# A change to a kernel

A Trainium2 kernel in raw Bass. Each change is traced through the code before it is run; then its result is given, and at the end why.

## The inputs

From the reference program:

~~~python
kernel_name = 'mk_prb_d1_jaxref_r8_c7115a'
_drawn_inputs = setup_inputs
def setup_inputs(seed: int=0):
    np.random.seed(seed)
    _w = jnp.asarray
    def _L0_attn_setup():
        import jax, jax.numpy as jnp
        import numpy as np
        D_MODEL = 128
        NUM_HEADS = 16
        D_K = D_MODEL // NUM_HEADS
        ROPE_THETA = 10000.0
        def _apply_rope(t):
            S, dk = (t.shape[-2], t.shape[-1])
            inv_freq = 1.0 / ROPE_THETA ** (jnp.arange(0, dk, 2) / dk)
            angles = jnp.outer(jnp.arange(S), inv_freq)
            cos = jnp.repeat(jnp.cos(angles), 2, axis=-1).astype(t.dtype)
            sin = jnp.repeat(jnp.sin(angles), 2, axis=-1).astype(t.dtype)
            t_even = t[..., 0::2]
            t_odd = t[..., 1::2]
            t_rot = jnp.stack([-t_odd, t_even], axis=-1).reshape(t.shape)
            return t * cos + t_rot * sin
        key = jax.random.key(seed)
        kx, kq, kk, kv, ko = jax.random.split(key, 5)
        B, S = (4, 256)
        std = (2.0 / (D_MODEL + D_MODEL)) ** 0.5
        def w(k):
            return jax.random.truncated_normal(k, -3.0, 3.0, (D_MODEL, D_MODEL), jnp.float32) * std
        return {'x': jax.random.normal(kx, (B, S, D_MODEL), jnp.float32), 'Wq': w(kq), 'Wk': w(kk), 'Wv': w(kv), 'Wo': w(ko)}
    _L0_attn_in = _L0_attn_setup()
    def _L0_ffn_setup():
        import jax, jax.numpy as jnp
        import numpy as np
        B, T, C, E, K, CAP, H = (8, 256, 128, 8, 2, 512, 512)
        key = jax.random.key(seed)
        ks = jax.random.split(key, 6)
        s = 0.02
        return {'x': jax.random.normal(ks[0], (B, T, C), jnp.float32), 'rw1': s * jax.random.normal(ks[1], (C, H), jnp.float32), 'rb1': jnp.zeros((H,), jnp.float32), 'rw2': s * jax.random.normal(ks[2], (H, E), jnp.float32), 'rb2': jnp.zeros((E,), jnp.float32), 'ew1': s * jax.random.normal(ks[3], (E, C, H), jnp.float32), 'eb1': jnp.zeros((E, H), jnp.float32), 'ew2': s * jax.random.normal(ks[4], (E, H, C), jnp.float32), 'eb2': jnp.zeros((E, C), jnp.float32)}
    _L0_ffn_in = _L0_ffn_setup()
    _d = {'L0_attn_x': _L0_attn_in['x'], 'L0_attn_Wq': _L0_attn_in['Wq'], 'L0_attn_Wk': _L0_attn_in['Wk'], 'L0_attn_Wv': _L0_attn_in['Wv'], 'L0_attn_Wo': _L0_attn_in['Wo'], 'L0_ffn_rw1': _L0_ffn_in['rw1'], 'L0_ffn_rb1': _L0_ffn_in['rb1'], 'L0_ffn_rw2': _L0_ffn_in['rw2'], 'L0_ffn_rb2': _L0_ffn_in['rb2'], 'L0_ffn_ew1': _L0_ffn_in['ew1'], 'L0_ffn_eb1': _L0_ffn_in['eb1'], 'L0_ffn_ew2': _L0_ffn_in['ew2'], 'L0_ffn_eb2': _L0_ffn_in['eb2']}
    _x0 = _d['L0_attn_x']
    _d['L0_attn_x'] = jax.random.normal(jax.random.fold_in(jax.random.key(seed), 1), (8, 512, 128), dtype=_x0.dtype)
    del _x0
    return _d
def setup_inputs(seed=0):
    import zlib
    import numpy as np
    out = dict(_drawn_inputs(seed))
    spreads = {'L0_ffn_rb1': (0.0, 0.1),
     'L0_ffn_rb2': (0.0, 0.1),
     'L0_ffn_eb1': (0.0, 0.719),
     'L0_ffn_eb2': (0.0, 0.1)}
    factors = {}
    for name, (base, spread) in spreads.items():
        noise = np.random.default_rng([zlib.crc32(name.encode()), seed]).standard_normal(out[name].shape)
        drawn = base * np.exp(spread * noise) if base else spread * noise
        out[name] = jnp.asarray(drawn.astype(out[name].dtype))
    for name, factor in factors.items():
        out[name] = (out[name] * factor).astype(out[name].dtype)
    return out
~~~

## The kernel

This version passes the check below. Parts that the changes do not touch are left out, as marked.

~~~python
from contextlib import ExitStack
import concourse.bass as bass
from concourse import mybir
F32 = mybir.dt.float32
BF16 = mybir.dt.bfloat16
U32 = mybir.dt.uint32
ALU = mybir.AluOpType
ACT = mybir.ActivationFunctionType
AXX = mybir.AxisListType.X
P = 128
HEADS = 16
PARTS = 3
# ... lines 13 to 16 left out
ROW = 132
TOKEN, FIRST, GAP, SECOND = 128, 129, 130, 131
EXPERT_FROM = 3
def at_least(eng, sem, value):
    if not isinstance(value, int) or value > 0:
        eng.wait_ge(sem, value)
def wait_first(eng, passed, sem, value):
    at_least(eng, sem, value)
    if not isinstance(value, int):
        eng.sem_inc(passed, 1)
def build(nc, x, Wq, Wk, Wv, Wo, rw1, rb1, rw2, rb2, ew1, eb1, ew2, eb2,
          ident_in, cos_in, sin_in, amask_in, tri_in, sel_in, erow_in, token_in, trash_in, zeros_in, out):
    B, S, C = x.shape
    E, _, H = ew1.shape
    CAP = S
    N = B * S
    NT = N // P
    TS = S // P
    HJ = H // P
    DK = C // HEADS
    QUADS = HEADS // 4
    MROW = TERMS * DK
    KROWS = 96
    SCALE = float(DK) ** -0.5
    VW = 32
    TOPS = 13
# ... lines 43 to 49 left out
    AUNITS = [(h, tiles) for h in range(4) for tiles in ([(0, 0), (1, P)], [(2, 0)], [(3, 0)])]
    NA = len(AUNITS)
# ... lines 52 to 54 left out
    slot_rows = nc.dram_tensor("slot_rows", (E * CAP, ROW), F32, kind="Internal").ap()
    ffn_rows = nc.dram_tensor("ffn_rows", (N + CAP, C), F32, kind="Internal").ap()
# ... lines 57 to 63 left out
    with ExitStack() as ctx:
        def sb(name, shape, dt=F32):
            return ctx.enter_context(nc.sbuf_tensor(name, shape, dt))
        def sem(name):
            return ctx.enter_context(nc.semaphore(name))
        banks = [ctx.enter_context(nc.psum_tensor(f"bank{i}", [P, 512], F32)) for i in range(8)]
        bank_a = banks[0:3]
        bank_b = banks[3:5]
        bank_o = banks[5]
        bank_proj = banks[6]
        bank_misc = banks[7]
        ident = sb("ident", [P, P])
        cosT = sb("cosT", [P, S])
        sinT = sb("sinT", [P, S])
        amask = sb("amask", [P, S])
        tri = sb("tri", [P, P])
        ones = sb("ones", [P, P])
# ... lines 81 to 83 left out
        wq = sb("wq", [P, C])
        wk = sb("wk", [P, C])
        wqr = sb("wqr", [P, C])
        wkr = sb("wkr", [P, C])
# ... lines 88 to 95 left out
        xnT = sb("xnT", [P, N])
# ... lines 97 to 106 left out
        hot = [sb(f"hot{k}", [P, NT * E]) for k in range(2)]
        picked = sb("picked", [P, NT * E])
        within = sb("within", [P, NT * E])
        totals = sb("totals", [P, NT * E])
        before = sb("before", [P, NT * E])
# ... lines 112 to 122 left out
        eo = sb("eo", [P, TS * C])
        xv = sb("xv", [P, S])
        rope = sb("rope", [P, 4, S])
# ... lines 126 to 128 left out
        K = sb("K", [P, QUADS, 4, S], BF16)
# ... lines 130 to 133 left out
        vaug = sb("vaug", [P, QUADS, TS, 4, VW])
# ... lines 135 to 137 left out
        rcomp = sb("rcomp", [P, 64])
        rbc = sb("rbc", [P, S])
        zrow = sb("zrow", [P, TS * ROW])
# ... lines 141 to 147 stand in the diff
            xv_loaded v_ready v_copied vaug_ready proj_ready rope_mul rope_sum part1 rest1 part2 part3
            qk_stored a_ready rowmax_done mt_ready negm_ready m_stored scores_ready exp_done probs_masked
            pv_done o_copied d_closed o_closed d_loaded o_loaded rec_ready rec_stored rec_spread rbc_loaded
            on_ready out_ready res_added
            dT_ready dT_copied weighed eh_ready eh_relu eo_ready eo_biased eo_ready_out eo_added weighing
            ffn_added out_stored dve_passed pool_passed""".split():
# ... lines 154 to 162 left out
        def sequences(body, eng):
            for b in range(EXPERT_FROM + 1):
                body(b, b >= EXPERT_FROM)
# ... lines 166 to 177 stand in the diff
        def _(sp):
            xt = x.rearrange("b (t p) c -> p (b t) c", p=P)
            ot = out.rearrange("b (t p) c -> p (b t) c", p=P)
            rest = res[:].rearrange("p (t c) -> p t c", c=C)
            def load_x(b):
                at_least(sp, s["x_loaded"], 16 * b)
                sp.dma_start(rest[:, bass.ds(b * TS, TS), :], xt[:, bass.ds(b * TS, TS), :]).then_inc(s["x_loaded"], 16)
# ... lines 185 to 190 stand in the diff
                for r in range(PARTS):
                    sp.dma_start(dst[:, :, r, :] if w == 0 else dst[:, r, :, :], parts[:, w]).then_inc(s["qk_stored"], 16)
            def load_slot(b, j):
                sp.wait_ge(s["qk_stored"], 96 * b + 96)
                for w, dst in ((0, Q), (1, K)):
                    src = qk_dram[bass.ds((2 * b + w) * P + j * 4 * DK, 4 * DK), :].rearrange("(h d) (t n) -> (d t) h n", d=DK, t=TERMS)
# ... lines 197 to 201 left out
            def store_o(b, j):
                g = QUADS * b + j
                sp.wait_ge(s["o_copied"], g + 1)
                sp.dma_start(o_dram[bass.ds(g * P, P), :], osb[:, j % 2, :]).then_inc(o_stored[j % 2], 16)
            def finish_gather(b):
                for p in range(2):
                    sp.wait_ge(o_stored[p], 16 * (2 * b + 2))
                od = o_dram[bass.ds(b * QUADS * P, QUADS * P), :].rearrange("(h r) n -> h r n", r=VW)
                sp.dma_start(d_dram[bass.ds(b * HEADS, HEADS), :], od[:, DK, :]).then_inc(s["d_closed"], 16)
                sp.dma_start(oc_dram[bass.ds(b * P, P), :].rearrange("(h d) n -> h d n", d=DK), od[:, 0:DK, :]).then_inc(s["o_closed"], 16)
            def finish_loads(b):
                sp.wait_ge(s["d_closed"], 16 * b + 16)
                sp.dma_start(dcomp[:], d_dram[bass.ds(b * HEADS, HEADS), :].rearrange("h (a n) -> (h a) n", n=64)).then_inc(s["d_loaded"], 16)
                sp.wait_ge(s["o_closed"], 16 * b + 16)
                at_least(sp, s["out_ready"], b)
                sp.dma_start(oT[:], oc_dram[bass.ds(b * P, P), :]).then_inc(s["o_loaded"], 16)
            def store_recip(b):
                sp.wait_ge(s["rec_ready"], b + 1)
                sp.dma_start(r_dram[bass.ds(b * HEADS, HEADS), :].rearrange("h (a n) -> (h a) n", n=64), rcomp[:]).then_inc(s["rec_stored"], 16)
            def spread_recip(b):
                sp.wait_ge(s["rec_stored"], 16 * b + 16)
                src = r_dram[bass.ds(b * HEADS, HEADS), :].rearrange("h (o n) -> h o n", o=1).broadcast_to([HEADS, DK, S])
                sp.dma_start(rb_dram[bass.ds(b * P, P), :].rearrange("(h d) n -> h d n", d=DK), src).then_inc(s["rec_spread"], 16)
            def load_recip(b):
                sp.wait_ge(s["rec_spread"], 16 * b + 16)
                at_least(sp, s["on_ready"], b)
                sp.dma_start(rbc[:], rb_dram[bass.ds(b * P, P), :]).then_inc(s["rbc_loaded"], 16)
            def load_xv(b):
                at_least(sp, s["v_ready"], b)
                sp.dma_start(xv[:], xnT[:, bass.ds(b * S, S)]).then_inc(s["xv_loaded"], 16)
            def load_expert(e, i):
                if i == 0:
                    sp.wait_ge(s["scattered"], 16 * 2 * NT)
# ... lines 235 to 237 left out
                sp.dma_start(dsp[:, i], slot_rows[bass.ds(e * CAP, CAP), :].rearrange("(t p) c -> p t c", p=P)).then_inc(ew_loaded[i], 16)
                sp.dma_start(w1s[:, i], ew1.rearrange("e c h -> (e c) h")[bass.ds(e * C, C), :]).then_inc(ew_loaded[i], 16)
                sp.dma_start(w2s[:, i], ew2.rearrange("e h c -> (e h) c")[bass.ds(e * H, H), :].rearrange("(j p) c -> p j c", p=P)).then_inc(ew_loaded[i], 16)
                sp.dma_start(b2s[:, i], eb2[bass.ds(e, 1), :].broadcast_to([P, C])).then_inc(ew_loaded[i], 16)
            def body(b, experts):
                last = is_last(b)
                e = 2 * (b - EXPERT_FROM)
                load_xv(b)
                if begun(b):
                    next_slot(b - 1, 3)
                else:
                    load_slot(b, 3)
                if experts:
                    load_expert(e, 0)
                if not last:
                    store_parts(b + 1, 0)
                if begun(b):
                    store_o(b - 1, 3)
                    finish_gather(b - 1)
                if not last:
                    store_parts(b + 1, 1)
                    next_slot(b, 0)
                if experts:
                    load_expert(e + 1, 1)
                if begun(b):
                    finish_loads(b - 1)
                store_o(b, 0)
                if not last:
                    next_slot(b, 1)
                if begun(b):
                    store_recip(b - 1)
                    spread_recip(b - 1)
                store_o(b, 1)
                if begun(b):
                    load_recip(b - 1)
                if not last:
                    next_slot(b, 2)
                store_o(b, 2)
            def load_ffn(b):
                at_least(sp, s["ffn_added"], b - 1)
                sp.dma_start(ffn[:, b % 2, :].rearrange("p (t c) -> p t c", c=C),
                             ffn_rows[b * S:(b + 1) * S, :].rearrange("(t p) c -> p t c", p=P)).then_inc(ffn_loaded[b % 2], 16)
# ... lines 280 to 286 stand in the diff
                load_slot(0, j)
            sequences(body, sp)
# ... lines 289 to 304 left out
        def _(dve):
            v = nc.vector
            v.memset(w2r[:], 0.0).then_inc(s["w2r_zero"], 1)
            v.memset(zrow[:], 0.0).then_inc(s["zrow_zero"], 1)
            v.memset(nhalf[:], -0.5).then_inc(s["sums_init"], 1)
            def layer_norm(b):
# ... lines 311 to 320 left out
                v.tensor_scalar(vpe[:], mv[:, :, 1], EPS, None, ALU.add).then_inc(s["var_ready"], 1)
# ... lines 322 to 333 left out
            def top_two(b):
                n = TOPS * b
                def next_step(ins, k):
                    ins.then_inc(s["topped"], 1)
                    dve.wait_ge(s["topped"], n + k)
                cols = bass.ds(b * TS * E, TS * E)
                pref = per_expert(erow[:, 0:E], TS)
                dve.wait_ge(s["lg_ready"], b + 1)
                next_step(v.tensor_tensor(grid(lg[0][:]), grid(bank_proj[:, 0:TS * E]), per_expert(b2r[:], TS), ALU.add), 1)
                for k in range(2):
                    cur, i = (lg[0], 1) if k == 0 else (lg[3], 7)
                    next_step(v.tensor_reduce(top[k][:], grid(cur[:]), AXX, ALU.max), i + 1)
                    next_step(v.tensor_tensor(grid(lg[1][:]), grid(cur[:]), wide(top[k][:], TS), ALU.is_equal), i + 2)
                    next_step(v.tensor_tensor(grid(lg[2][:]), grid(lg[1][:]), pref, ALU.mult), i + 3)
                    next_step(v.tensor_reduce(top[2][:], grid(lg[2][:]), AXX, ALU.max), i + 4)
                    next_step(v.tensor_tensor(grid(hot[k][:, cols]), grid(lg[2][:]), wide(top[2][:], TS), ALU.is_equal), i + 5)
                    if k == 0:
                        next_step(v.scalar_tensor_tensor(out=lg[3][:], in0=hot[0][:, cols], scalar=-BIG, in1=lg[0][:],
                                                         op0=ALU.mult, op1=ALU.add), 7)
                next_step(v.tensor_tensor(gap[:, bass.ds(b * TS, TS)], top[1][:], top[0][:], ALU.subtract), TOPS)
            def router(b):
                if not is_last(b):
                    layer_norm(b + 1)
# ... lines 357 to 380 stand in the diff
                    dve.wait_ge(s["rope_mul"], 2 * i + 2)
                    at_least(dve, s["part3"], i - 1)
                    v.tensor_tensor(qk[:, w, :], rope[:, 2 * w, :], rope[:, 2 * w + 1, :], ALU.add).then_inc(s["rope_sum"], 1)
                elif k == 1:
                    dve.wait_ge(s["part1"], i + 1)
                    v.tensor_tensor(qk[:, w, :], qk[:, w, :], parts[:, w, 0, :], ALU.subtract).then_inc(s["rest1"], 1)
                else:
                    dve.wait_ge(s["part2"], i + 1)
                    v.tensor_tensor(parts[:, w, 2, :], qk[:, w, :], parts[:, w, 1, :], ALU.subtract).then_inc(s["part3"], 1)
            def rowmax(b, j, a):
                h, tiles = AUNITS[a]
                g = QUADS * b + j
                bank = bank_a[a % 3]
                if a == 0:
                    at_least(dve, s["mt_ready"], g - 1)
                wait_first(dve, s["dve_passed"], s["a_ready"], NA * g + a + 1)
                for qt, c in tiles:
                    n = P * (qt + 1)
                    v.tensor_tensor_reduce(bank[:, c:c + n], bank[:, c:c + n], amask[:, S - n:S], 1.0, -BIG, ALU.add, ALU.max,
                                           rmax[:, j % 2, 4 * h + qt:4 * h + qt + 1]).then_inc(s["rowmax_done"], 1)
            def neg_max(b, j):
                g = QUADS * b + j
                dve.wait_ge(s["mt_ready"], g + 1)
                at_least(dve, s["m_stored"], 16 * g)
                v.tensor_scalar(negm[:, 0, :], bank_misc[0:16, 0:P], -1.0, None, ALU.mult).then_inc(s["negm_ready"], 1)
                dve.wait_ge(s["negm_ready"], 2 * g + 1)
                v.scalar_tensor_tensor(out=negm[:, 1, :], in0=bank_misc[0:16, 0:P], scalar=-1.0, in1=negm[:, 0, :],
                                       op0=ALU.mult, op1=ALU.subtract).then_inc(s["negm_ready"], 1)
# ... lines 409 to 412 left out
            def finish_norm(b):
                dve.wait_ge(s["o_loaded"], 16 * b + 16)
                dve.wait_ge(s["rbc_loaded"], 16 * b + 16)
                v.tensor_tensor(oT[:], oT[:], rbc[:], ALU.mult).then_inc(s["on_ready"], 1)
            def finish_add(b):
                dve.wait_ge(s["out_ready"], b + 1)
                r = res[:, bass.ds(b * S, S)]
                v.tensor_tensor(r, bank_misc[:], r, ALU.add).then_inc(s["res_added"], 1)
# ... lines 421 to 438 left out
            def expert_out(e, i):
# ... lines 440 to 442 left out
                v.tensor_tensor(eo[:].rearrange(tc, c=C), bank_proj[:].rearrange(tc, c=C),
                                b2s[:, i].rearrange("p (o c) -> p o c", o=1).broadcast_to([P, TS, C]), ALU.add).then_inc(s["eo_biased"], 1)
                dve.wait_ge(s["eo_biased"], e + 1)
                v.tensor_tensor(eo[:].rearrange(tc, c=C), eo[:].rearrange(tc, c=C),
                                ew[4][:, i].rearrange("p (t o) -> p t o", o=1).broadcast_to([P, TS, C]), ALU.mult).then_inc(s["eo_ready_out"], 1)
            def body(b, experts):
                last = is_last(b)
                e = 2 * (b - EXPERT_FROM)
                for j in range(QUADS):
                    for a in range(NA):
                        if j < 2:
                            rowmax(b, j + 2, a)
                        elif not last:
                            rowmax(b + 1, j - 2, a)
                        if a == 2 and j < 3:
                            neg_max(b, j + 1)
                        elif a == 2 and not last:
                            neg_max(b + 1, 0)
                        if j == 0 and not last:
                            if a in (1, 3, 7, 9):
                                i = (1, 3, 7, 9).index(a)
                                ropes(b + 1, i // 2, i % 2)
                            if a in (4, 6, 8):
                                split(b + 1, 0, a // 2 - 2)
                            if a in (9, 11):
                                split(b + 1, 1, (a - 9) // 2)
                        if j == 1 and a == 1 and not last:
                            split(b + 1, 1, 2)
                        if begun(b):
                            if (j, a) == (2, 1):
                                finish_recip(b - 1)
                            if (j, a) == (3, 7):
                                finish_norm(b - 1)
                            if (j, a) == (3, 11):
                                finish_add(b - 1)
                        if experts:
                            if (j, a) == (1, 7):
                                weigh(e, 0)
                            if (j, a) == (2, 3):
                                expert_out(e, 0)
                            if (j, a) == (2, 7):
# ... lines 484 to 502 stand in the diff
            step(v.tensor_tensor(xrow[:, :, SECOND], small[0][:], small[2][:], ALU.mult))
            step(v.tensor_tensor(xrow[:, :, GAP], small[2][:], xrow[:, :, SECOND], ALU.subtract))
            dve.wait_ge(s["counts_copied"], 1)
            for e in range(E):
                ins = v.tensor_tensor_scan(grid(before[:])[:, :, e], grid(totals[:])[:, :, e], zrow[:, 0:NT], 0.0, ALU.add, ALU.add)
            step(ins)
            step(v.tensor_tensor(before[:], before[:], totals[:], ALU.subtract))
            step(v.tensor_tensor(before[:], before[:], within[:], ALU.add))
            for k in range(2):
                step(v.tensor_tensor(within[:], before[:], hot[k][:], ALU.mult))
                step(v.tensor_reduce(small[3][:], grid(within[:]), AXX, ALU.add))
                step(v.tensor_tensor(grid(totals[:]), grid(hot[k][:]), base, ALU.mult))
                first = xrow[:, :, FIRST] if k == 0 else small[4][:]
                step(v.tensor_reduce(first, grid(totals[:]), AXX, ALU.add))
                step(v.tensor_scalar(small[5][:], small[3][:], float(CAP), FAR_SLOT, ALU.is_gt, ALU.mult))
# ... lines 518 to 528 stand in the diff
                if b == B - 1:
                    finish_norm(b)
                    finish_add(b)
# ... lines 532 to 534 left out
                v.tensor_tensor(r, r, ffn[:, b % 2, :], ALU.add).then_inc(s["ffn_added"], 1)
        @block.gpsimd
        def _(pool):
            p = nc.gpsimd
            def keep_xn(b):
                pool.wait_ge(s["var_ready"], 3 * b + 3)
                at_least(pool, s["xn_ready"], b)
                p.tensor_tensor(rstd[:], vpe[:], nhalf[:], ALU.pow).then_inc(s["rstd_ready"], 1)
                pool.wait_ge(s["xn_ready"], b + 1)
# ... lines 544 to 550 stand in the diff
                    pool.wait_ge(s["slots_ready"], 1)
                    pool.wait_ge(s["slots_zeroed"], 16 * E)
                    pool.wait_ge(s["rows_ready"], 16)
                k, t = SCATTERS[i]
                p.indirect_dma_start(slot_rows, bass.IndirectOffsetOnAxis(ap=slot[:, k, t:t + 1], axis=0),
                                     xrow[:, t, :], None, bounds_check=E * CAP - 1, oob_is_err=False).then_inc(s["scattered"], 16)
# ... lines 557 to 561 left out
            def expert_back(e, i):
                pool.wait_ge(s["ffn_zeroed"], 16 * (B + 1))
                pool.wait_ge(s["eo_ready_out"], e + 1)
                wait_first(pool, s["pool_passed"], s["eo_added"], 16 * TS * e)
                for t in range(TS):
                    p.indirect_dma_start(ffn_rows, bass.IndirectOffsetOnAxis(ap=back[:, i, t:t + 1], axis=0),
                                         eo[:, t * C:(t + 1) * C], None, bounds_check=N + CAP - 1, oob_is_err=True,
                                         compute_op=ALU.add).then_inc(s["eo_added"], 16)
            def body(b, experts):
                e = 2 * (b - EXPERT_FROM)
                for j in range(QUADS):
                    g = QUADS * b + j
                    for u, unit in enumerate(UNITS):
                        n = NU * g + u
                        wait_first(pool, s["pool_passed"], s["exp_done"], n + 1)
                        tile, pattern = diagonal(probs[:, j % 2, u * 512:(u + 1) * 512], unit)
                        p.affine_select(out=tile, in_=tile, compare_op=ALU.is_ge, fill=0.0, base=0, pattern=pattern,
                                        channel_multiplier=-1).then_inc(s["probs_masked"], 1)
                        if u == 8:
                            at_least(pool, s["pv_done"], QUADS * (b - 1) + j + 1)
                            wait_first(pool, s["pool_passed"], s["v_copied"], b + 1)
                            p.tensor_scalar(vaug[:, j, :, :, 0:DK], vstage[:, :, 4 * j:4 * j + 4, :], 1.0, 0.0,
                                            ALU.mult, ALU.add).then_inc(s["vaug_ready"], 1)
                        if isinstance(b, int) and b < EXPERT_FROM:
                            for i in range(len(SCATTERS) * n // SPREAD, len(SCATTERS) * (n + 1) // SPREAD):
                                scatter(i)
                        if experts and (j, u) == (2, 5):
# ... lines 589 to 595 stand in the diff
            a = nc.scalar
            act.dma_start(ident[:], ident_in).then_inc(s["ident_loaded"], 16)
            act.dma_start(bias_rows[0:HJ, :], rb1.rearrange("(j p) -> j p", p=P)).then_inc(s["bias_loaded"], 16)
            act.dma_start(bias_rows[HJ:, :], eb1.rearrange("e (j p) -> (e j) p", p=P)).then_inc(s["bias_loaded"], 16)
            act.dma_start(w1r, rw1).then_inc(s["router_loaded"], 16)
            act.wait_ge(s["w2r_zero"], 1)
            act.dma_start(w2r[:, :, 0:E], rw2.rearrange("(j p) e -> p j e", p=P)).then_inc(s["router_loaded"], 16)
            act.dma_start(b2r[:], rb2.rearrange("(o e) -> o e", o=1).broadcast_to([P, E])).then_inc(s["router_loaded"], 16)
            act.dma_start(sel[:], sel_in).then_inc(s["router_loaded"], 16)
            for dst, src in ((wq, Wq), (wk, Wk), (wv, Wv), (wo, Wo), (cosT, cos_in), (sinT, sin_in), (amask, amask_in)):
                act.dma_start(dst[:], src).then_inc(s["attn_loaded"], 16)
# ... lines 607 to 619 stand in the diff
            act.wait_ge(s["biases_ready"], 1)
            a.copy(biases[:], bank_misc[:, 0:HJ * (E + 1)]).then_inc(s["biases_copied"], 1)
            copy_xnT(0)
            act.wait_ge(s["biases_copied"], 1)
            def router(b):
                for h in range(HJ):
                    act.wait_ge(s["hid_ready"], HJ * b + h + 1)
                    if h == 0:
                        at_least(act, s["lgT_ready"], b)
                    a.activation(hid[:, h, :], bank_b[h % 2][:], ACT.Relu, bias=biases[:, h:h + 1]).then_inc(s["hid_relu"], 1)
                if not is_last(b):
                    copy_xnT(b + 1)
# ... lines 632 to 638 stand in the diff
                    act.wait_ge(s["rope_sum"], i + 1)
                    at_least(act, s["qk_stored"], 96 * b)
                    a.copy(parts[:, w, 0, :], qk[:, w, :]).then_inc(s["part1"], 1)
                else:
                    act.wait_ge(s["rest1"], i + 1)
                    a.copy(parts[:, w, 1, :], qk[:, w, :]).then_inc(s["part2"], 1)
            def evict_o(b, j):
                act.wait_ge(s["pv_done"], QUADS * b + j + 1)
                at_least(act, o_stored[j % 2], 16 * (2 * b + j // 2))
                a.copy(osb[:, j % 2, :], bank_o[:]).then_inc(s["o_copied"], 1)
            def store_max(b, j):
                g = QUADS * b + j
                act.wait_ge(s["negm_ready"], 2 * g + 2)
                act.dma_start(m_dram[bass.ds(g * 16, 16), :], negm[:].rearrange("p k q -> p (k q)")).then_inc(s["m_stored"], 16)
            def load_max(b, j):
# ... lines 654 to 656 left out
                act.dma_start(Q[MROW:MROW + 2, j].rearrange("p h (t q) -> p (h t) q", q=P),
                              m_dram[bass.ds(g * 16, 16), :].rearrange("a (k q) -> k a q", k=2)).then_inc(m_loaded[j], 16)
            def turn_rows(e):
                act.wait_ge(s["dT_ready"], e + 1)
                at_least(act, s["eh_ready"], HJ * e)
                a.copy(dspT[:], bank_misc[:]).then_inc(s["dT_copied"], 1)
            def relu(e, h):
# ... lines 664 to 666 left out
                a.activation(hid[:, h, :], (bank_proj, bank_misc)[h % 2][:], ACT.Relu,
                             bias=biases[:, bass.ds(HJ * e + HJ + h, 1)]).then_inc(s["eh_relu"], 1)
            def body(b, experts):
                last = is_last(b)
                e = 2 * (b - EXPERT_FROM)
                for j in range(QUADS):
                    g = QUADS * b + j
                    for u in range(NU):
# ... lines 675 to 690 left out
                        if j == 0 and u == 7:
                            act.wait_ge(s["v_ready"], b + 1)
                            at_least(act, s["vaug_ready"], QUADS * b)
                            a.copy(vstage[:].rearrange("p t h d -> p (t h d)"), bank_misc[:]).then_inc(s["v_copied"], 1)
# ... lines 695 to 701 left out
                        if u == 8:
                            if j > 0:
# ... lines 704 to 720 stand in the diff
            evict_o(B - 1, 3)
        @block.tensor
        def _(pe):
            t = nc.tensor
            def turn_xn(b):
                pe.wait_ge(s["xn_ready"], b + 1)
                at_least(pe, s["xnT_copied"], b)
                for i in range(TS):
                    ins = t.transpose(bank_a[0][:, i * P:(i + 1) * P], xn[:, i, :], ident[:])
                ins.then_inc(s["xnT_ready"], 1)
            def sum_logits(b):
                pe.wait_ge(s["lgT_copied"], b + 1)
                at_least(pe, s["topped"], TOPS * b)
                for i in range(TS):
                    ins = t.matmul(bank_proj[:, i * E:(i + 1) * E], lgT[:, i * P:(i + 1) * P], sel[:], start=True, stop=True)
                ins.then_inc(s["lg_ready"], 1)
            def router(b):
                for h in range(HJ):
                    if h == 0:
                        pe.wait_ge(s["xnT_copied"], b + 1)
                    at_least(pe, s["hid_relu"], HJ * b + h - 1)
                    t.matmul(bank_b[h % 2][:], w1r[:, h * P:(h + 1) * P], xnT[:, bass.ds(b * S, S)], start=True, stop=True).then_inc(s["hid_ready"], 1)
                    if h == 1 and begun(b):
                        sum_logits(b - 1)
                if not is_last(b):
                    turn_xn(b + 1)
                pe.wait_ge(s["hid_relu"], HJ * b + HJ)
                at_least(pe, s["lgT_copied"], b)
                for h in range(HJ):
                    ins = t.matmul(bank_o[32 * h:32 * h + 32, :], w2r[:, h, :], hid[:, h, :], start=True, stop=True)
                ins.then_inc(s["lgT_ready"], 1)
            pe.wait_ge(s["ident_loaded"], 16)
            pe.wait_ge(s["bias_loaded"], 32)
# ... lines 754 to 765 stand in the diff
                for i in range(TS):
                    ins = t.matmul(bank_misc[:, i * P:(i + 1) * P], xv[:, i * P:(i + 1) * P], wv[:], start=True, stop=True)
                ins.then_inc(s["v_ready"], 1)
            def scores_a(b, j, a):
                h, tiles = AUNITS[a]
                g = QUADS * b + j
                before_it = 16 * g + 4 * (a // 3) + (0, 2, 3)[a % 3]
                at_least(pe, s["rowmax_done"], before_it - 4 + (2, 1, 1)[a % 3])
                if a == 0:
                    pe.wait_ge(slot_loaded[j], 48 * (b + 1))
                for qt, c in tiles:
                    ins = t.matmul(bank_a[a % 3][:, c:c + P * (qt + 1)], Q[0:KROWS, j, h, qt * P:(qt + 1) * P],
                                   K[0:KROWS, j, h, 0:P * (qt + 1)], start=True, stop=True)
                ins.then_inc(s["a_ready"], 1)
            def turn_max(b, j):
                g = QUADS * b + j
                pe.wait_ge(s["rowmax_done"], 16 * (g + 1))
                if j == 2:
                    pe.wait_ge(s["v_copied"], b + 1)
                if j == 1:
                    at_least(pe, s["res_added"], b - 1)
                t.transpose(bank_misc[0:16, 0:P], rmax[:, j % 2, :], ident[:]).then_inc(s["mt_ready"], 1)
# ... lines 788 to 820 left out
            def expert_hidden(e, i, h, maxima):
# ... lines 822 to 828 left out
                t.matmul((bank_proj, bank_misc)[h % 2][:], w1s[:, i, h * P:(h + 1) * P], dspT[:], start=True, stop=True).then_inc(s["eh_ready"], 1)
# ... lines 830 to 837 left out
            def body(b, experts):
                last = is_last(b)
                e = 2 * (b - EXPERT_FROM)
                for j in range(QUADS):
                    done = 0
                    turned = QUADS * b + j + 2
                    for u in range(NU):
# ... lines 845 to 854 left out
                        if u == 1:
# ... lines 856 to 859 left out
                            elif not last:
                                turn_max(b + 1, 0)
                        for _ in range(A_BESIDE[u]):
                            if j < 2:
                                scores_a(b, j + 2, done)
                            elif not last:
                                scores_a(b + 1, j - 2, done)
# ... lines 867 to 875 left out
                                weigh_v(b - 1, 3, u // 2)
                        if j == 3 and u == 9 and begun(b):
# ... lines 878 to 900 stand in the diff
            pe.wait_ge(s["res_added"], B - 1)
            project_o(B - 1, QUADS * B)
def constants(B, S, DK, E, CAP):
    import numpy as np
    f = np.float32
    N = B * S
# ... lines 907 to 917 left out
    erow = np.concatenate([E - np.arange(E), CAP * np.arange(E)]).astype(f)
    token = (q[:, None] + P * np.arange(N // P)[None, :]).astype(f)
    return {
        "ident": np.eye(P, dtype=f),
        "cosT": np.ascontiguousarray(np.tile(cos.T, (HEADS, 1))),
        "sinT": np.ascontiguousarray(np.tile(sin.T, (HEADS, 1))),
# ... lines 924 to 933 left out
def kernel(**inputs):
# ... lines 935 to 939 left out
    B, S, C = inputs["L0_attn_x"].shape
    E = inputs["L0_ffn_ew1"].shape[0]
# ... lines 942 to 951 left out
~~~

## The check

Each version is built for the chip and then run in the instruction-level simulator with its race detector on. The run must end, and the outputs must be finite and agree with the reference within bounds. A version can fail by a data race, a semaphore race, a deadlock, NaN or inf, wrong values, a read of memory that it has not written, or a refusal by the build. The simulator fills memory that was never written with NaN and refuses most reads of bytes that still belong to an earlier tile. The race detector takes semaphore waits and drains, with what follows from them, as order. Queue order serves between TensorE's matmuls and transposes, except in the row-tile case below; on another engine it does not order a compute instruction's write after an earlier compute instruction's read, whatever the distance. It also counts as data races, when nothing orders them, two engines on one PSUM bank and 32-partition quadrant, reads included; two matmuls from different row tiles of one tiling mode into one bank and quadrant; and two Pool instructions in which different Q7 cores both read or both write the same 16 partitions, the cores being counted from each operand's start partition. A wait on an engine's compute instruction covers its earlier compute instructions. Most reads of SBUF or PSUM bytes last written under another tensor's name are refused, padding included.

## Change 1, to the kernel above

~~~diff
--- before.py
+++ after.py
@@ -141,7 +141,7 @@
         ffn = rope
         s = {}
         for name in """ident_loaded bias_loaded router_loaded route_loaded attn_loaded x_loaded w2r_zero zrow_zero
-            sums_init init_done rotated
+            sums_init init_done ones_set rotated
             var_ready rstd_ready xn_ready xn_kept xnT_ready xnT_copied hid_ready hid_relu lgT_ready lgT_copied
             lg_ready topped biases_ready biases_copied picked_ready counts_ready counts_copied gap_exp
             route slots_ready rows_ready slots_zeroed ffn_zeroed scattered
@@ -166,12 +166,6 @@
             with eng.Fori(EXPERT_FROM + 1, B - 1) as b:
                 body(b, True)
             body(B - 1, False)
-        def router_steps(body, eng):
-            body(0)
-            body(1)
-            with eng.Fori(2, B - 1) as b:
-                body(b)
-            body(B - 1)
         def is_last(b):
             return isinstance(b, int) and b == B - 1
         @block.sync
@@ -185,6 +179,13 @@
             load_x(0)
             with sp.Fori(1, B) as b:
                 load_x(b)
+            sp.wait_ge(s["zrow_zero"], 1)
+            with sp.Fori(0, E) as e:
+                sp.dma_start(slot_rows[bass.ds(e * CAP, CAP), :].rearrange("(t p) c -> p t c", p=P),
+                             zrow[:].rearrange("p (t c) -> p t c", c=ROW)).then_inc(s["slots_zeroed"], 16)
+            with sp.Fori(0, B + 1) as b:
+                sp.dma_start(ffn_rows[bass.ds(b * S, S), :].rearrange("(t p) c -> p t c", p=P),
+                             zrow[:, 0:TS * C].rearrange("p (t c) -> p t c", c=C)).then_inc(s["ffn_zeroed"], 16)
             def store_parts(b, w):
                 sp.wait_ge(s["part3"], 2 * b + w + 1)
                 dst = qk_dram[bass.ds((2 * b + w) * P, P), :].rearrange("p (i j n) -> p i j n", i=PARTS, j=PARTS)
@@ -280,7 +281,8 @@
             def store_out(b):
                 sp.wait_ge(s["ffn_added"], b + 1)
                 sp.dma_start(ot[:, b * TS:(b + 1) * TS, :], rest[:, b * TS:(b + 1) * TS, :]).then_inc(s["out_stored"], 16)
-            sp.wait_ge(s["init_done"], 4)
+            sp.wait_ge(s["init_done"], 1)
+            sp.wait_ge(s["ones_set"], 2)
             store_parts(0, 0)
             store_parts(0, 1)
             for j in range(3):
@@ -357,24 +359,21 @@
                 if begun(b):
                     top_two(b - 1)
             layer_norm(0)
+            dve.wait_ge(s["route_loaded"], 16 * 4)
+            dve.wait_ge(s["router_loaded"], 16 * 4)
             v.memset(ones[:], 1.0).then_inc(s["sums_init"], 1)
             v.memset(Q[64:KROWS], 0.0).then_inc(s["init_done"], 1)
-            v.memset(K[64:KROWS], 1.0).then_inc(s["init_done"], 1)
-            v.memset(vaug[:, 0:2], 1.0).then_inc(s["init_done"], 1)
-            v.memset(vaug[:, 2:4], 1.0).then_inc(s["init_done"], 1)
+            router(0)
             dve.wait_ge(s["attn_loaded"], 16 * 7)
             for w, wr in ((wq, wqr), (wk, wkr)):
                 src = w[:].rearrange("p (i k) -> p i k", k=2)
                 dst = wr[:].rearrange("p (i k) -> p i k", k=2)
                 v.tensor_scalar(dst[:, :, 0], src[:, :, 1], -1.0, None, ALU.mult).then_inc(s["rotated"], 1)
                 v.tensor_copy(dst[:, :, 1], src[:, :, 0]).then_inc(s["rotated"], 1)
-            dve.wait_ge(s["route_loaded"], 16 * 4)
-            dve.wait_ge(s["router_loaded"], 16 * 4)
-            router_steps(router, dve)
-            def ropes(b, w, k):
+            def ropes(b, w, k, bank=bank_proj):
                 dve.wait_ge(s["proj_ready"], 4 * b + 2 * w + k + 1)
                 at_least(dve, s["rope_sum"], 2 * (b - 1) + w + 1)
-                v.tensor_tensor(rope[:, 2 * w + k, :], bank_proj[:], (cosT if k == 0 else sinT)[:], ALU.mult).then_inc(s["rope_mul"], 1)
+                v.tensor_tensor(rope[:, 2 * w + k, :], bank[:], (cosT if k == 0 else sinT)[:], ALU.mult).then_inc(s["rope_mul"], 1)
             def split(b, w, k):
                 i = 2 * b + w
                 if k == 0:
@@ -484,19 +483,30 @@
                                 weigh(e + 1, 1)
                             if (j, a) == (3, 3):
                                 expert_out(e + 1, 1)
-            top_two(B - 1)
+            router(1)
             for w in range(2):
                 for k in range(2):
-                    ropes(0, w, k)
-                for k in range(3):
+                    ropes(0, w, k, bank_a[1 + k])
+                split(0, w, 0)
+            for k in range(1, 3):
+                for w in range(2):
                     split(0, w, k)
+            with dve.Fori(2, B - 1) as b:
+                router(b)
+            router(B - 1)
+            for a in range(3):
+                rowmax(0, 0, a)
+            top_two(B - 1)
+            v.tensor_tensor(picked[:], hot[0][:], hot[1][:], ALU.add).then_inc(s["picked_ready"], 1)
+            for a in range(3, NA):
+                rowmax(0, 0, a)
+            neg_max(0, 0)
             count = [0]
             def step(ins):
                 count[0] += 1
                 ins.then_inc(s["route"], 1)
                 dve.wait_ge(s["route"], count[0])
             base = per_expert(erow[:, E:2 * E], NT)
-            v.tensor_tensor(picked[:], hot[0][:], hot[1][:], ALU.add).then_inc(s["picked_ready"], 1)
             dve.wait_ge(s["gap_exp"], 1)
             step(v.tensor_scalar(small[1][:], small[0][:], 1.0, None, ALU.add))
             step(v.reciprocal(small[2][:], small[1][:]))
@@ -518,11 +528,8 @@
                 step(v.scalar_tensor_tensor(out=small[6][:], in0=small[3][:], scalar=-1.0, in1=first, op0=ALU.add, op1=ALU.add))
                 step(v.tensor_tensor(slot[:, k, :], small[6][:], small[5][:], ALU.add))
             v.tensor_copy(small[7][:, 0:1], small[6][:, 0:1]).then_inc(s["slots_ready"], 1)
-            for j in range(2):
-                for a in range(NA):
-                    rowmax(0, j, a)
-                if j == 0:
-                    neg_max(0, 0)
+            for a in range(NA):
+                rowmax(0, 1, a)
             sequences(body, dve)
             finish_recip(B - 1)
             for b in range(B):
@@ -544,7 +551,13 @@
                 p.tensor_copy(xrow[:, bass.ds(b * TS, TS), 0:C], xn[:]).then_inc(s["xn_kept"], 1)
             pool.wait_ge(s["sums_init"], 1)
             keep_xn(0)
-            with pool.Fori(1, B) as b:
+            for b in range(1, 3):
+                pool.wait_ge(s["xn_kept"], b)
+                p.memset(K[64:KROWS, 2 * b - 2:2 * b], 1.0).then_inc(s["ones_set"], 1)
+                pool.wait_ge(s["ones_set"], b)
+                keep_xn(b)
+            p.memset(vaug[:], 1.0).then_inc(s["ones_set"], 1)
+            with pool.Fori(3, B) as b:
                 keep_xn(b)
             def scatter(i):
                 if i == 0:
@@ -589,7 +602,7 @@
                             expert_back(e, 0)
                         if experts and (j, u) == (3, 5):
                             expert_back(e + 1, 1)
-            pool.wait_ge(s["init_done"], 4)
+            pool.wait_ge(s["ones_set"], 3)
             sequences(body, pool)
         @block.scalar
         def _(act):
@@ -607,13 +620,6 @@
             for dst, src in ((tri, tri_in), (erow, erow_in), (trash, trash_in)):
                 act.dma_start(dst[:], src).then_inc(s["route_loaded"], 16)
             act.dma_start(small[7][:], token_in).then_inc(s["route_loaded"], 16)
-            act.wait_ge(s["zrow_zero"], 1)
-            for e in range(E):
-                act.dma_start(slot_rows.rearrange("(e t p) c -> e p t c", p=P, t=TS)[e],
-                              zrow[:].rearrange("p (t c) -> p t c", c=ROW)).then_inc(s["slots_zeroed"], 16)
-            for i in range(B + 1):
-                act.dma_start(ffn_rows.rearrange("(b t p) c -> b p t c", p=P, t=TS)[i],
-                              zrow[:, 0:TS * C].rearrange("p (t c) -> p t c", c=C)).then_inc(s["ffn_zeroed"], 16)
             def copy_xnT(b):
                 act.wait_ge(s["xnT_ready"], b + 1)
                 a.copy(xnT[:, bass.ds(b * S, S)], bank_a[0][:]).then_inc(s["xnT_copied"], 1)
@@ -632,7 +638,6 @@
                 act.wait_ge(s["lgT_ready"], b + 1)
                 at_least(act, s["lg_ready"], b)
                 a.copy(lgT[:], bank_o[:]).then_inc(s["lgT_copied"], 1)
-            router_steps(router, act)
             def part(b, w, k):
                 i = 2 * b + w
                 if k == 0:
@@ -704,17 +709,22 @@
                                 evict_o(b, j - 1)
                             elif begun(b):
                                 evict_o(b - 1, 3)
-            for w in range(2):
-                for k in range(2):
+            router(0)
+            router(1)
+            for k in range(2):
+                for w in range(2):
                     part(0, w, k)
+            with act.Fori(2, B - 1) as b:
+                router(b)
+            router(B - 1)
             act.wait_ge(s["topped"], TOPS * B)
             a.activation(small[0][:], gap[:], ACT.Exp).then_inc(s["gap_exp"], 1)
             act.wait_ge(s["route_loaded"], 16 * 4)
             act.wait_ge(s["xn_kept"], B)
             a.copy(xrow[:, :, TOKEN], small[7][:]).then_inc(s["rows_ready"], 16)
             act.wait_ge(s["counts_ready"], 1)
-            a.copy(within[:], bank_misc[:, 0:NT * E])
-            a.copy(totals[:], bank_misc[:, NT * E:2 * NT * E]).then_inc(s["counts_copied"], 1)
+            a.copy(within[:], bank_proj[:, 0:NT * E])
+            a.copy(totals[:], bank_proj[:, NT * E:2 * NT * E]).then_inc(s["counts_copied"], 1)
             store_max(0, 0)
             load_max(0, 0)
             sequences(body, act)
@@ -754,12 +764,13 @@
             t.transpose(bank_misc[:, 0:HJ * (E + 1)], bias_rows[:], ident[0:HJ * (E + 1), 0:HJ * (E + 1)]).then_inc(s["biases_ready"], 1)
             turn_xn(0)
             pe.wait_ge(s["router_loaded"], 16 * 4)
-            router_steps(router, pe)
-            def project(b, w, k):
-                at_least(pe, s["rope_mul"], 4 * b + 2 * w + k)
+            router(0)
+            router(1)
+            def project(b, w, k, bank=bank_proj, banks=1):
+                at_least(pe, s["rope_mul"], 4 * b + 2 * w + k + 1 - banks)
                 if w == 0 and k == 0:
                     at_least(pe, s["eo_biased"], 2 * (b - 1 - EXPERT_FROM))
-                t.matmul(bank_proj[:], ((wq, wqr), (wk, wkr))[w][k][:], xnT[:, bass.ds(b * S, S)], start=True, stop=True).then_inc(s["proj_ready"], 1)
+                t.matmul(bank[:], ((wq, wqr), (wk, wkr))[w][k][:], xnT[:, bass.ds(b * S, S)], start=True, stop=True).then_inc(s["proj_ready"], 1)
             def project_v(b):
                 pe.wait_ge(s["xv_loaded"], 16 * b + 16)
                 pe.wait_ge(s["negm_ready"], 2 * (QUADS * b + 2))
@@ -878,23 +889,29 @@
                             project_o(b - 1, QUADS * (b + 1) + (0 if last else 1))
             pe.wait_ge(s["attn_loaded"], 16 * 7)
             pe.wait_ge(s["rotated"], 4)
+            for i in range(4):
+                project(0, i // 2, i % 2, bank_a[1 + i % 2], 2)
+            with pe.Fori(2, B - 1) as b:
+                router(b)
+            router(B - 1)
+            pe.wait_ge(s["xnT_copied"], B)
+            pe.wait_ge(s["rope_mul"], 4)
+            for a in range(3):
+                scores_a(0, 0, a)
             sum_logits(B - 1)
-            pe.wait_ge(s["topped"], TOPS * (B - 1) + 1)
-            for i in range(4):
-                project(0, i // 2, i % 2)
+            for a in range(3, NA):
+                scores_a(0, 0, a)
+                if a == 6:
+                    pe.wait_ge(s["route_loaded"], 16 * 4)
+                    pe.wait_ge(s["sums_init"], 2)
+                    pe.wait_ge(s["picked_ready"], 1)
+                    t.matmul(bank_proj[:, 0:NT * E], tri[:], picked[:], start=True, stop=True)
+                    t.matmul(bank_proj[:, NT * E:2 * NT * E], ones[:], picked[:], start=True, stop=True).then_inc(s["counts_ready"], 1)
             pe.wait_ge(s["biases_copied"], 1)
-            pe.wait_ge(s["route_loaded"], 16 * 4)
-            pe.wait_ge(s["sums_init"], 2)
-            pe.wait_ge(s["picked_ready"], 1)
-            t.matmul(bank_misc[:, 0:NT * E], tri[:], picked[:], start=True, stop=True)
-            t.matmul(bank_misc[:, NT * E:2 * NT * E], ones[:], picked[:], start=True, stop=True).then_inc(s["counts_ready"], 1)
-            pe.wait_ge(s["xnT_copied"], B)
-            for j in range(2):
-                for a in range(NA):
-                    scores_a(0, j, a)
-                if j == 0:
-                    pe.wait_ge(s["counts_copied"], 1)
-                    turn_max(0, 0)
+            turn_max(0, 0)
+            for a in range(NA):
+                scores_a(0, 1, a)
+            pe.wait_ge(s["counts_copied"], 1)
             sequences(body, pe)
             for kt in range(TS):
                 weigh_v(B - 1, 3, kt)
~~~

### Trace

1. The hunks, in order.
 - The names gain `ones_set`, and `router_steps` goes.
 - SP takes over zeroing `slot_rows` and `ffn_rows` from ACT. Its later wait becomes `init_done` 1 plus `ones_set` 2.
 - DVE keeps only the memset of Q rows 64 to 95. The route and router waits move up, and `router(0)` precedes the rotation of wq and wk. `ropes` gains a bank.
 - DVE's tail is reordered: router(1), ropes and splits for b=0 out of bank_a[1..2], routers 2..B-1, three rowmax units, top_two(B-1), picked, the other rowmax units, neg_max(0,0), the slot arithmetic, rowmax(0,1).
 - Pool sets the ones of K in halves and of vaug between keep_xn calls.
 - ACT splits its routers around `part`, and the counts are read from bank_proj.
 - PE is reordered to match, with the counts matmuls in bank_proj.

2. Sizes: B=8, S=512, TS=4, NT=32, E=8, H=512, HJ=4, NA=12. Two counts blocks of NT*E=256 fp32 make 512, exactly one bank, so bank_proj holds them.

3. Zeroing. Does zrow exist before SP reads it? `sp.wait_ge(s["zrow_zero"], 1)` follows DVE's memset. For e=0, 3 and 7, rows e*512 to e*512+511 are written, TS*P=512. For b=0..8, ffn_rows ends at 9*512=4608=N+CAP. The totals 128 and 144 are what Pool awaits (`16 * E`, `16 * (B + 1)`). The Trainium skill warns that only a full DMA count proves that data landed; the printed waits take the full totals. Closed.

4. Pool's K memsets. The operand starts at partition 64, so counting from the start gives core 0 partitions 64 to 79, while keep_xn, starting at 0, gives those to core 4. Can the two overlap? Before the memset, `pool.wait_ge(s["xn_kept"], b)`: b=1 needs keep_xn(0) done, b=2 keep_xn(1). After it, `pool.wait_ge(s["ones_set"], b)` holds back keep_xn(b). The vaug memset covers 128 partitions from 0, the same core split as its neighbours. Each side is fenced. The Trainium skill says consecutive Pool instructions are no barrier between Q7 cores, and these waits supply it.

5. Who may touch K, Q and vaug before the ones land? SP's load_slot writes Q and K after `init_done` 1 and `ones_set` 2, so both K halves (quads 0-1 and 2-3) and Q are set. Count 2 cannot come from vaug, whose increment is third. PE reads these rows after slot_loaded, hence after that wait. vaug's 0:DK columns are written by Pool after `ones_set` 3, and vaug_ready, being later on Pool, covers the memset. DVE now supplies only one init_done increment, and both printed waits for 4 were changed.

6. Startup progress. PE router(0) needs xn_ready 2 for turn_xn(1), and DVE router(0) runs layer_norm(1). PE router(1) needs xn_ready 3, from DVE router(1)'s layer_norm(2), after the rotation, which needs only attn_loaded, a run of ACT DMAs issued early. The inner lines of layer_norm are left out. Pool keep_xn(1) waits only for its own first K memset besides DVE counts. top_two(0) in DVE router(1) needs lg_ready 1, which PE gives in router(1) at h=1 after ACT's lgT_copied 1. No cycle.

7. Projection for b=0. i=0,1,2,3 write bank_a[1],[2],[1],[2], with rope_mul limits -1, 0, 1, 2. i=2 reuses bank 1 after the first multiply, i=3 bank 2 after the second. DVE `ropes(0, w, k, bank_a[1 + k])` reads the same banks, waiting for proj_ready 1..4. turn_xn uses only bank_a[0]. cosT and sinT are covered by DVE's attn_loaded 112. Does PE see wqr? It waits for `rotated` 4.

8. Splits. DVE order is (w0,k0), (w1,k0), (w0,k1), (w1,k1), (w0,k2), (w1,k2). ACT order is part(0,0,0), part(0,1,0), part(0,0,1), part(0,1,1). part1 reaches 1 then 2 after rope_sum 1, 2; rest1 1, 2 follow; part2 1, 2; part3 1, 2. Each DVE rewrite of qk waits on part1, whose ACT copy had read it. SP's store_parts(0,0) and (0,1) want part3 1 and 2 in that order. ACT reaches `part` after router(1), which needs nothing from DVE's later steps, so all engines arrive at the loop from 2.

9. First scores. PE waits `xnT_copied` B, so ACT has left bank_a[0], and `rope_mul` 4, so DVE has left bank_a[1..2]. For a=0,1,2 the rowmax limits are -2, -1, 0. slot_loaded[0] comes from SP, which needs only steps 5 and 8. DVE rowmax a=0..2 wait for a_ready 1..3. Then sum_logits(7) waits lgT_copied 8 and topped 91; DVE router(7) ran top_two(6), giving 13*7=91.

10. Could scores and top_two(7) wait on each other? a=3,4,5 need rowmax_done 2, 3, 4, all from units 0..2. a=6 needs 8-4+2=6, from rowmax unit 3, which DVE runs after top_two(7) and picked. top_two(7) needs lg_ready 8, issued by PE before a=3. It proceeds. After a=6 PE waits picked_ready 1, already past.

11. Bank_proj with counts: DVE's last read is the first step of top_two(7), and picked_ready is later on DVE after its topped waits, so PE's write is ordered. ACT reads after counts_ready. Next PE writer is project(1,0,0) in body 0, whose rope_mul limit of 4 is already met and protects nothing; `pe.wait_ge(s["counts_copied"], 1)` just before sequences orders it against ACT.

12. Bank_misc: its earlier reader is ACT's biases copy, and PE waits biases_copied before turn_max(0,0). That transpose needs rowmax_done 16, met by all twelve units (four heads of four tiles). DVE neg_max(0,0) waits mt_ready 1. PE does not wait for counts_copied before turn_max, and the counts no longer live there. ACT's store_max waits negm_ready 2, after the counts copies.

13. The wait on counts_copied sits after scores_a(0,1,*). Unit 3 there needs rowmax_done 18, from DVE rowmax(0,1,0), behind the slot arithmetic, which needs counts_copied and gap_exp from ACT. ACT needs topped 104, xn_kept 8 and counts_ready, all supplied earlier; Pool's vaug memset only delays xn_kept. No cycle.

14. Remaining moves: `ones` is read after sums_init 2; tri after route_loaded; DVE's b2r and erow are guarded by the raised waits ahead of router(0). load_xv(0) follows part3, itself after xnT_copied 1; load_xv(1) follows v_ready 1, after PE's xnT_copied B.

15. Weighing. No step left a fault open. The riskiest new accesses are the Pool memsets from partition 64, closed by the xn_kept and ones_set waits on either side, and bank_proj's reuse, closed by the late counts_copied wait. The forecast is a clean run, with residual doubt over lines left out in layer_norm.

Verdict before the run: it passes the check (chance of passing: 85 in 100).

### Result

The version passed the check.

## Why change 1 passed

A near version failed with a data race:

~~~text
RaceCondition: Serialization hazard (Pool instruction with Q7 core 4 writing SBUF partitions 64-79 then Pool instruction with Q7 core 0 writing SBUF partitions 64-79): the earlier instruction is Pool instruction #7 and engine Pool is only synchronized with Pool instructions through #6 when the current instruction issues; two Q7 cores both reading, or both writing, the same 16 SBUF partitions at the same time can corrupt data and hang the Pool engine (seen on trn2 hardware). Make the Pool engine wait for the earlier instruction's completion before it issues the current one.
Earlier instruction:
[cut]
~~~

From that version to this one:

~~~diff
--- before.py
+++ after.py
@@ -142,5 +142,5 @@
         s = {}
         for name in """ident_loaded bias_loaded router_loaded route_loaded attn_loaded x_loaded w2r_zero zrow_zero
-            sums_init init_done rotated
+            sums_init init_done ones_set rotated
             var_ready rstd_ready xn_ready xn_kept xnT_ready xnT_copied hid_ready hid_relu lgT_ready lgT_copied
             lg_ready topped biases_ready biases_copied picked_ready counts_ready counts_copied gap_exp
@@ -282,5 +282,6 @@
                 sp.wait_ge(s["ffn_added"], b + 1)
                 sp.dma_start(ot[:, b * TS:(b + 1) * TS, :], rest[:, b * TS:(b + 1) * TS, :]).then_inc(s["out_stored"], 16)
-            sp.wait_ge(s["init_done"], 4)
+            sp.wait_ge(s["init_done"], 1)
+            sp.wait_ge(s["ones_set"], 2)
             store_parts(0, 0)
             store_parts(0, 1)
@@ -551,9 +552,10 @@
             pool.wait_ge(s["sums_init"], 1)
             keep_xn(0)
-            p.memset(K[64:KROWS, 0:2], 1.0).then_inc(s["init_done"], 1)
-            keep_xn(1)
-            p.memset(K[64:KROWS, 2:4], 1.0).then_inc(s["init_done"], 1)
-            keep_xn(2)
-            p.memset(vaug[:], 1.0).then_inc(s["init_done"], 1)
+            for b in range(1, 3):
+                pool.wait_ge(s["xn_kept"], b)
+                p.memset(K[64:KROWS, 2 * b - 2:2 * b], 1.0).then_inc(s["ones_set"], 1)
+                pool.wait_ge(s["ones_set"], b)
+                keep_xn(b)
+            p.memset(vaug[:], 1.0).then_inc(s["ones_set"], 1)
             with pool.Fori(3, B) as b:
                 keep_xn(b)
@@ -601,5 +603,5 @@
                         if experts and (j, u) == (3, 5):
                             expert_back(e + 1, 1)
-            pool.wait_ge(s["init_done"], 4)
+            pool.wait_ge(s["ones_set"], 3)
             sequences(body, pool)
         @block.scalar
~~~

The place most open to failure is Pool's interleaving of the K memsets with `keep_xn`. `p.memset(K[64:KROWS, 2 * b - 2:2 * b], 1.0)` starts at partition 64, so its core 0 writes partitions 64-79. The writes of `keep_xn` start at partition 0, so there core 4 has 64-79. Two Q7 cores writing the same 16 partitions must not overlap, and Pool's own order does not prevent it. The message states this rule; the Trainium skill adds that consecutive Pool instructions are no barrier between the cores.

The near version ran `keep_xn(0)` and then the memset with no wait between. Its message names that pattern: core 4 writing, then core 0 writing, with Pool instruction #7 not waited for. Likely #7 is the `tensor_copy` that ends `keep_xn(0)`; the message does not name the lines.

Here `pool.wait_ge(s["xn_kept"], b)` completes the earlier `keep_xn` before each memset. `pool.wait_ge(s["ones_set"], b)` completes the memset before the next `keep_xn`; no run of a version lacking only this second wait is shown. The vaug memset starts at partition 0, with the same core split as its neighbours. In the kernel before the change the K memset was on DVE, so Pool had no such pair.

On a chip. No chip run of this version is shown, and a pass in the simulator leaves that open.

The trace in hindsight. The forecast was right, and step 4 decided it: it counted cores from the operand's start partition, found core 0 against core 4 on 64 to 79, and closed both sides with the `xn_kept` and `ones_set` waits. The near version's message confirms the first side.

Step 1 is false in "DVE keeps only the memset of Q rows 64 to 95": `v.memset(ones[:], 1.0)` stays on DVE as well. Nothing later rests on it, since step 14 reads `ones` after `sums_init` 2.

The pass settles, for the simulator, the residual doubt about the lines left out in `layer_norm`, on which step 6 rested.

To carry over. When memsets move to Pool between other Pool instructions, compare the operands' start partitions: where different Q7 cores write the same 16 partitions, look for a completion wait on both sides of the moved instruction.
